# Loading of later x tiles split between an indirect gather on the Pool queue and a small plain DMA on the Activation queue, with the transpose moved later in each tile

A Trainium2 kernel in raw Bass, reviewed for correctness before it was run.

## The reference

~~~python
import numpy as np
import jax
import jax.numpy as jnp
def _softmax(x, axis=-1):
    return jax.nn.softmax(x, axis=axis)
def _gelu(x):
    return jax.nn.gelu(x, approximate=True)
def _silu(x):
    return jax.nn.silu(x)
def _sigmoid(x):
    return jax.nn.sigmoid(x)
def _layernorm(x, axis=-1, eps=1e-05):
    m = jnp.mean(x, axis=axis, keepdims=True)
    v = jnp.var(x, axis=axis, keepdims=True)
    return (x - m) / jnp.sqrt(v + eps)
def _scatter_add(tgt, idx, src, axis=0):
    return tgt.at[idx].add(src)
def _segment_sum(src, seg, n):
    return jax.ops.segment_sum(src, seg, n)
kernel_name = 'mk_rec_standalone_d1_rec_r8_19b5a3'
def setup_inputs(seed: int=0):
    np.random.seed(seed)
    _w = jnp.asarray
    def _rec_inputs():
        import jax
        import jax.numpy as jnp
        _rk = jax.random.key(seed)
        r_x = 7.22013e-05 + 1.00017 * jax.random.normal(jax.random.fold_in(_rk, 1), (2048, 32, 64), jnp.float32)
        return r_x
    r_x = _rec_inputs()
    def _L0_rec_setup():
        import jax, jax.numpy as jnp
        import numpy as np
        from itertools import combinations
        NUM_FIELDS = 32
        INPUT_DIM = 64
        BATCH = 512
        PAIRS = np.array(list(combinations(range(NUM_FIELDS), 2)), dtype=np.int32)
        key = jax.random.key(seed)
        k1, k2 = jax.random.split(key)
        x = jax.random.normal(k1, (BATCH, NUM_FIELDS, INPUT_DIM), dtype=jnp.float32)
        W = jax.random.normal(k2, (PAIRS.shape[0], INPUT_DIM, INPUT_DIM), dtype=jnp.float32) * 0.05
        return {'x': x, 'W': W}
    _L0_rec_all = _L0_rec_setup()
    _L0_rec_in = {k: v for k, v in _L0_rec_all.items() if k in ('W',)}
    del _L0_rec_all
    return {'r_x': r_x, 'L0_rec_W': _L0_rec_in['W']}
def reference(r_x, L0_rec_W):
    import jax
    import jax.numpy as jnp
    def _L0_rec_ref(x, W):
        import jax, jax.numpy as jnp
        import numpy as np
        from itertools import combinations
        NUM_FIELDS = 32
        INPUT_DIM = 64
        BATCH = 512
        PAIRS = np.array(list(combinations(range(NUM_FIELDS), 2)), dtype=np.int32)
        pi = jnp.asarray(PAIRS[:, 0])
        pj = jnp.asarray(PAIRS[:, 1])
        xi = x[:, pi, :]
        xj = x[:, pj, :]
        proj = jnp.einsum('bpd,pod->bpo', xi, W)
        return proj * xj
    y = _L0_rec_ref(r_x, L0_rec_W)
    return y
_drawn_inputs = setup_inputs
def setup_inputs(seed=0):
    import zlib
    import numpy as np
    out = dict(_drawn_inputs(seed))
    spreads = {}
    factors = {}
    for name, (base, spread) in spreads.items():
        noise = np.random.default_rng([zlib.crc32(name.encode()), seed]).standard_normal(out[name].shape)
        drawn = base * np.exp(spread * noise) if base else spread * noise
        out[name] = jnp.asarray(drawn.astype(out[name].dtype))
    for name, factor in factors.items():
        out[name] = (out[name] * factor).astype(out[name].dtype)
    return out
~~~

## The kernel before

This version passed the check below.

~~~python
from contextlib import ExitStack
import concourse.bass as bass
from concourse import mybir
F32 = mybir.dt.float32
ALU = mybir.AluOpType
ACT = mybir.ActivationFunctionType
P = 128
BANK = 512
UNIT = 2 * BANK
TURN_BEFORE = 10
LOAD_BEFORE = 3
WARM_UP = 16
MERGED = [[0, 1], [2, 3], [4, 5, 6], [7, 8, 9, 10]]
DMA_SCRATCH = 1024
def pair_index(i, j, fields):
    return i * (2 * fields - i - 1) // 2 + (j - i - 1)
def plan(fields, dim):
    fit = UNIT // dim
    steps, groups = [], []
    for i in range(0, fields // 2, 2):
        cut = fit if fields - 1 - i > fit + fit // 2 else fit // 2
        groups.append([len(steps), len(steps) + 1])
        steps.append(([(i, i + 1, cut)], [(i + 1, i + 2, cut)]))
        steps.append(([(i, i + 1 + cut, fields - 1 - i - cut)], [(i + 1, i + 2 + cut, fields - 2 - i - cut)]))
    def whole(*of):
        return [(i, i + 1, fields - 1 - i) for i in of]
    groups += [[len(steps), len(steps) + 1], [len(steps) + 2, len(steps) + 3], [len(steps) + 4]]
    steps += [(whole(16), whole(17)), (whole(18), whole(19)), (whole(20), whole(21)), (whole(22), whole(23)),
              (whole(24, 30, 26, 28), whole(25, 29, 27))]
    return steps, groups
def w_columns(fields, dim):
    at, ends = {}, [0, 0]
    for i in range(fields - 1):
        at[i] = ends[i % 2]
        ends[i % 2] += (fields - 1 - i) * dim
    return at, ends
def place(segments, dim):
    at, places = 0, []
    for _, _, n in segments:
        if at % BANK + n * dim > BANK and n * dim <= BANK:
            at = -(-at // BANK) * BANK
        places.append(at)
        at += n * dim
    assert at <= UNIT
    return places
class Tile:
    def __init__(self, number, parity, half, last=False):
        self.number, self.parity, self.half, self.last = number, parity, half, last
        self.first = isinstance(number, int) and number == 0
def field_pair_project(nc, x, w, ident, out, fields, dim):
    batch = x.shape[0]
    tiles = batch // P
    steps, groups = plan(fields, dim)
    w_at, w_ends = w_columns(fields, dim)
    assert 2 * dim == P and fields == 32 and tiles % 2 == 0 and tiles >= 4
    assert all(2 * c == fields * dim for c in (UNIT,))
    whole_tile = list(range(TURN_BEFORE)) + ["turn"] + list(range(TURN_BEFORE, len(steps)))
    last_tile = list(range(len(steps)))
    per_tile = len(whole_tile) // 2
    assert len(whole_tile) % 2 == 0
    def items(tile):
        for n, item in enumerate(last_tile if tile.last else whole_tile):
            yield item, (1 + n) % 2, tile.number * per_tile + (1 + n) // 2
    pool_steps = [s for s in range(len(steps) - 1) if s % 3 != 2]
    group_of = {s: g for g, group in enumerate(groups) for s in group}
    def group_range(g):
        segments = [seg for s in groups[g] for unit in steps[s] for seg in unit]
        first = min(pair_index(i, j, fields) for i, j, _ in segments)
        assert sum(n for _, _, n in segments) == max(
            pair_index(i, j, fields) + n for i, j, n in segments) - first
        return first, sum(n for _, _, n in segments)
    slot_of = [next(k for k, merged in enumerate(MERGED) if g in merged) for g in range(len(groups))]
    slots = len(MERGED)
    slot_range = [(group_range(m[0])[0], sum(group_range(g)[1] for g in m)) for m in MERGED]
    ends = {s: max(w_at[i] + (j - i - 1 + n) * dim for i, j, n in steps[s][0]) for s in range(len(steps))}
    w_cuts = [0, BANK] + [ends[s] for s in range(0, 4)] + [ends[s] for s in (5, 7, 9, 11, 13, 15)] + [
        w_ends[1], w_ends[0]]
    assert w_cuts == sorted(set(w_cuts))
    def w_needed(segments):
        to = max(w_at[i] + (j - i - 1 + n) * dim for i, j, n in segments)
        return next(c for c in range(len(w_cuts) - 1) if w_cuts[c + 1] >= to)
    def every_tile(emit):
        for t in range(tiles):
            emit(Tile(t, t % 2, t // 2, last=t == tiles - 1))
    def each_tile(eng, emit):
        emit(Tile(0, 0, 0))
        with eng.Fori(0, (tiles - 2) // 2) as t:
            emit(Tile(2 * t + 1, 1, t))
            emit(Tile(2 * t + 2, 0, t + 1))
        emit(Tile(tiles - 1, 1, tiles // 2 - 1, last=True))
    with ExitStack() as ctx:
        def sb(name, shape, dt=F32):
            return ctx.enter_context(nc.sbuf_tensor(name, shape, dt))
        def sem(name):
            return ctx.enter_context(nc.semaphore(name))
        w_sb = sb("w_sb", [P, w_ends[0]])
        x_sb = [sb(f"x_sb{h}", [P, fields * dim]) for h in range(2)]
        x_t = [sb(f"x_t{h}", [P, fields // 2, P]) for h in range(2)]
        ident_sb = sb("ident_sb", [P, P])
        staged = [sb(f"staged{k}", [P, n * dim]) for k, (_, n) in enumerate(slot_range)]
        proj = [[ctx.enter_context(nc.psum_tensor(f"proj{b}{h}", [P, UNIT], F32)) for h in range(2)]
                for b in range(2)]
        ident_loaded = sem("ident_loaded")
        x_first_loaded = [sem(f"x_first_loaded{h}") for h in range(2)]
        x_second_loaded = sem("x_second_loaded")
        x_loaded = [sem(f"x_loaded{h}") for h in range(2)]
        w_loaded = [sem(f"w_loaded{c}") for c in range(len(w_cuts) - 1)]
        filled = [[sem(f"filled{b}{h}") for h in range(2)] for b in range(2)]
        emptied = [[sem(f"emptied{b}{h}") for h in range(2)] for b in range(2)]
        pool_scaled = [sem(f"pool_scaled{g}") for g in range(len(groups))]
        stored = [sem(f"stored{k}") for k in range(slots)]
        block = ctx.enter_context(nc.Block())
        def slot_free(eng, tile, k):
            if not tile.first:
                eng.wait_ge(stored[k], 16 * (tile.number + len(MERGED[k]) - 1))
        def staged_part(s, i, j, n):
            k = slot_of[group_of[s]]
            to = (pair_index(i, j, fields) - slot_range[k][0]) * dim
            return staged[k][:, to:to + n * dim]
        @block.sync
        def _(sp):
            def emit(tile):
                where = {item: (b, use) for item, b, use in items(tile)}
                fine = tile.first or tile.last
                for these in [[g] for g in range(len(groups))] if fine else MERGED:
                    k, g = slot_of[these[0]], these[-1]
                    first, n = group_range(these[0])[0], sum(group_range(h)[1] for h in these)
                    pooled = [h for h in these if any(s in pool_steps for s in groups[h])]
                    if pooled and these[0] == 0:
                        sp.wait_ge(pool_scaled[pooled[-1]], tile.number + 1)
                    b, use = where[groups[g][-1]]
                    sp.wait_ge(emptied[b][groups[g][-1] not in pool_steps], use + 1)
                    if pooled and these[0] > 0:
                        sp.wait_ge(pool_scaled[pooled[-1]], tile.number + 1)
                    at = (first - slot_range[k][0]) * dim
                    sp.dma_start(out[bass.ds(tile.number * P, P), first * dim:(first + n) * dim],
                                 staged[k][:, at:at + n * dim]).then_inc(stored[k], 16)
            half = fields * dim // 2
            sp.dma_start(x_sb[0][:, 0:half], x[0:P, 0:half]).then_inc(x_first_loaded[0], 16)
            sp.dma_start(w_sb[:, w_cuts[0]:w_cuts[1]], w[:, w_cuts[0]:w_cuts[1]]).then_inc(w_loaded[0], 16)
            sp.dma_start(x_sb[0][:, half:], x[0:P, half:]).then_inc(x_first_loaded[1], 16)
            for c in range(1, len(w_cuts) - 2):
                sp.dma_start(w_sb[:, w_cuts[c]:w_cuts[c + 1]], w[:, w_cuts[c]:w_cuts[c + 1]]
                             ).then_inc(w_loaded[c], 16)
            c = len(w_cuts) - 2
            sp.dma_start(w_sb[0:dim, w_cuts[c]:w_cuts[c + 1]], w[0:dim, w_cuts[c]:w_cuts[c + 1]]
                         ).then_inc(w_loaded[c], 16)
            sp.dma_start(x_sb[1][:], x[P:2 * P, :]).then_inc(x_second_loaded, 16)
            every_tile(emit)
            for k in range(slots):
                sp.wait_ge(stored[k], 16 * (tiles - 2 + 2 * len(MERGED[k])))
        @block.gpsimd
        def _(pool):
            def load_x(tile):
                _, b, use = list(items(Tile(tile.number - 1, 1 - tile.parity, None)))[-1]
                pool.wait_ge(emptied[b][1], use + 1)
                pool.wait_ge(pool_scaled[group_of[pool_steps[-1]]], tile.number)
                pool.dma_start(x_sb[1 - tile.parity][:], x[bass.ds((tile.number + 1) * P, P), :]
                              ).then_inc(x_loaded[1 - tile.parity], 16)
            def emit(tile):
                for item, b, use in items(tile):
                    if item == LOAD_BEFORE and not tile.first and not tile.last:
                        load_x(tile)
                    if item not in pool_steps:
                        continue
                    for i, j, n in steps[item][1]:
                        product = staged_part(item, i, j, n)
                        pool.wait_ge(emptied[b][1], use + 1)
                        last = nc.gpsimd.tensor_tensor(
                            product, product, x_sb[tile.parity][:, j * dim:(j + n) * dim], ALU.mult)
                    g = group_of[item]
                    if item == max(s for s in groups[g] if s in pool_steps):
                        last.then_inc(pool_scaled[g], 1)
            every_tile(emit)
        @block.scalar
        def _(act):
            act.dma_start(ident_sb[:], ident).then_inc(ident_loaded, 16)
            def turned_out(b, use, to):
                for h in range(2):
                    act.wait_ge(filled[b][h], use + 1)
                    nc.scalar.activation(x_t[to][:, h * (UNIT // P):(h + 1) * (UNIT // P), :].rearrange(
                        "p k b -> p (k b)"), proj[b][h][:], ACT.Copy).then_inc(emptied[b][h], 1)
            def emit(tile):
                for item, b, use in items(tile):
                    if item == "turn":
                        turned_out(b, use, 1 - tile.parity)
                    elif item in pool_steps:
                        (i, j, n), = steps[item][1]
                        k = slot_of[group_of[item]]
                        if item == min(s for s in pool_steps if slot_of[group_of[s]] == k):
                            slot_free(act, tile, k)
                        act.wait_ge(filled[b][1], use + 1)
                        nc.scalar.activation(staged_part(item, i, j, n), proj[b][1][:, 0:n * dim],
                                             ACT.Copy).then_inc(emptied[b][1], 1)
            turned_out(0, 0, 0)
            every_tile(emit)
        @block.tensor
        def _(pe):
            def turn(b, of, h):
                for n in range(UNIT // P):
                    k = h * (UNIT // P) + n
                    last = nc.tensor.transpose(proj[b][h][:, n * P:(n + 1) * P],
                                               x_sb[of][:, k * P:(k + 1) * P], ident_sb[:])
                last.then_inc(filled[b][h], 1)
            def pieces(segments):
                for (i, j, n), at in zip(segments, place(segments, dim)):
                    col, left = w_at[i] + (j - i - 1) * dim, n * dim
                    while left:
                        width = min(left, BANK - at % BANK)
                        yield i, col, at, width
                        at, col, left = at + width, col + width, left - width
            def project(tile, s, b, use):
                if tile.first:
                    for h in range(2):
                        pe.wait_ge(w_loaded[w_needed(steps[s][h])], 16)
                for h in range(2):
                    if not (tile.first and use == 0):
                        pe.wait_ge(emptied[b][h], use)
                    half = slice(h * dim, (h + 1) * dim)
                    for i, col, at, width in pieces(steps[s][h]):
                        last = nc.tensor.matmul(
                            proj[b][h][:, at:at + width], x_t[tile.parity][half, i // 2, :],
                            w_sb[half, col:col + width], start=True, stop=True)
                    last.then_inc(filled[b][h], 1)
            def emit(tile):
                for item, b, use in items(tile):
                    if item == "turn":
                        if tile.first:
                            pe.wait_ge(x_second_loaded, 16)
                        else:
                            pe.wait_ge(x_loaded[1 - tile.parity], 16 * (tile.half + tile.parity))
                        for h in range(2):
                            pe.wait_ge(emptied[b][h], use)
                            turn(b, 1 - tile.parity, h)
                    else:
                        project(tile, item, b, use)
            pe.wait_ge(ident_loaded, 16)
            for _ in range(WARM_UP):
                nc.tensor.transpose(proj[1][0][:, 0:P], ident_sb[:], ident_sb[:])
            for h in range(2):
                pe.wait_ge(x_first_loaded[h], 16)
                turn(0, 0, h)
            for h in range(2):
                pe.wait_ge(emptied[0][h], 1)
            each_tile(pe, emit)
        @block.vector
        def _(dve):
            def emit(tile):
                if tile.first:
                    for h in range(2):
                        dve.wait_ge(x_first_loaded[h], 16)
                for item, b, use in items(tile):
                    if item == "turn":
                        continue
                    k = slot_of[group_of[item]]
                    if item == groups[MERGED[k][0]][0]:
                        slot_free(dve, tile, k)
                    for h in range(2):
                        if h and item in pool_steps:
                            continue
                        dve.wait_ge(filled[b][h], use + 1)
                        segments = steps[item][h]
                        for (i, j, n), at in zip(segments, place(segments, dim)):
                            last = nc.vector.tensor_tensor(
                                staged_part(item, i, j, n), proj[b][h][:, at:at + n * dim],
                                x_sb[tile.parity][:, j * dim:(j + n) * dim], ALU.mult)
                        last.then_inc(emptied[b][h], 1)
            every_tile(emit)
def kernel(r_x, L0_rec_W):
    import numpy as np
    import concourse.bacc as bacc
    from concourse.bass_utils import run_bass_kernel_spmd
    batch, fields, dim = r_x.shape
    pairs = L0_rec_W.shape[0]
    w_turned = np.asarray(L0_rec_W).transpose(2, 0, 1).reshape(dim, pairs * dim)
    columns = [[], []]
    for i in range(fields - 1):
        first = pair_index(i, i + 1, fields) * dim
        columns[i % 2].append(w_turned[:, first:first + (fields - 1 - i) * dim])
    halves = [np.concatenate(c, axis=1) for c in columns]
    w = np.zeros((2 * dim, halves[0].shape[1]), np.float32)
    for h in range(2):
        w[h * dim:(h + 1) * dim, :halves[h].shape[1]] = halves[h]
    arrays = {
        "x_dram": np.ascontiguousarray(r_x).reshape(batch, fields * dim),
        "w_dram": w,
        "ident_dram": np.eye(P, dtype=np.float32),
    }
    nc = bacc.Bacc("TRN2", target_bir_lowering=False, num_devices=1,
                   dynamic_dma_scratch_size=DMA_SCRATCH)
    aps = [nc.dram_tensor(n, a.shape, F32, kind="ExternalInput").ap() for n, a in arrays.items()]
    out = nc.dram_tensor("out_dram", (batch, pairs * dim), F32, kind="ExternalOutput").ap()
    field_pair_project(nc, *aps, out, fields, dim)
    r = run_bass_kernel_spmd(nc, [arrays], core_ids=[0])
    return r.results[0]["out_dram"].reshape(batch, pairs, dim)
~~~

## The change

Tiles 2 to 15 of `x` now arrive in two parts. Pool issues an indirect gather whose row table marks partitions 12 to 19 as out of bounds, so those rows are skipped, and ScalarE's queue fetches those eight rows with an ordinary DMA into the same buffer. The TensorE transposes of the next tile move from before step 10 to before step 16, which gives both loads more time to land. TensorE waits for both load semaphores before it transposes.

~~~diff
--- before.py
+++ after.py
@@ -1,18 +1,21 @@
 from contextlib import ExitStack
 import concourse.bass as bass
 from concourse import mybir
 F32 = mybir.dt.float32
+U32 = mybir.dt.uint32
 ALU = mybir.AluOpType
 ACT = mybir.ActivationFunctionType
 P = 128
 BANK = 512
 UNIT = 2 * BANK
-TURN_BEFORE = 10
+TURN_BEFORE = 16
 LOAD_BEFORE = 3
 WARM_UP = 16
 MERGED = [[0, 1], [2, 3], [4, 5, 6], [7, 8, 9, 10]]
 DMA_SCRATCH = 1024
+SKIPPED = range(12, 20)
+NO_ROW = 1 << 20
 def pair_index(i, j, fields):
     return i * (2 * fields - i - 1) // 2 + (j - i - 1)
 def plan(fields, dim):
     fit = UNIT // dim
@@ -46,9 +49,9 @@
 class Tile:
     def __init__(self, number, parity, half, last=False):
         self.number, self.parity, self.half, self.last = number, parity, half, last
         self.first = isinstance(number, int) and number == 0
-def field_pair_project(nc, x, w, ident, out, fields, dim):
+def field_pair_project(nc, x, w, ident, rows, out, fields, dim):
     batch = x.shape[0]
     tiles = batch // P
     steps, groups = plan(fields, dim)
     w_at, w_ends = w_columns(fields, dim)
@@ -96,15 +99,18 @@
         w_sb = sb("w_sb", [P, w_ends[0]])
         x_sb = [sb(f"x_sb{h}", [P, fields * dim]) for h in range(2)]
         x_t = [sb(f"x_t{h}", [P, fields // 2, P]) for h in range(2)]
         ident_sb = sb("ident_sb", [P, P])
+        rows_sb = sb("rows_sb", [P, tiles], U32)
         staged = [sb(f"staged{k}", [P, n * dim]) for k, (_, n) in enumerate(slot_range)]
         proj = [[ctx.enter_context(nc.psum_tensor(f"proj{b}{h}", [P, UNIT], F32)) for h in range(2)]
                 for b in range(2)]
         ident_loaded = sem("ident_loaded")
+        rows_loaded = sem("rows_loaded")
         x_first_loaded = [sem(f"x_first_loaded{h}") for h in range(2)]
         x_second_loaded = sem("x_second_loaded")
         x_loaded = [sem(f"x_loaded{h}") for h in range(2)]
+        x_rest_loaded = [sem(f"x_rest_loaded{h}") for h in range(2)]
         w_loaded = [sem(f"w_loaded{c}") for c in range(len(w_cuts) - 1)]
         filled = [[sem(f"filled{b}{h}") for h in range(2)] for b in range(2)]
         emptied = [[sem(f"emptied{b}{h}") for h in range(2)] for b in range(2)]
         pool_scaled = [sem(f"pool_scaled{g}") for g in range(len(groups))]
@@ -145,8 +151,9 @@
             c = len(w_cuts) - 2
             sp.dma_start(w_sb[0:dim, w_cuts[c]:w_cuts[c + 1]], w[0:dim, w_cuts[c]:w_cuts[c + 1]]
                          ).then_inc(w_loaded[c], 16)
             sp.dma_start(x_sb[1][:], x[P:2 * P, :]).then_inc(x_second_loaded, 16)
+            sp.dma_start(rows_sb[:], rows).then_inc(rows_loaded, 16)
             every_tile(emit)
             for k in range(slots):
                 sp.wait_ge(stored[k], 16 * (tiles - 2 + 2 * len(MERGED[k])))
         @block.gpsimd
@@ -154,13 +161,18 @@
             def load_x(tile):
                 _, b, use = list(items(Tile(tile.number - 1, 1 - tile.parity, None)))[-1]
                 pool.wait_ge(emptied[b][1], use + 1)
                 pool.wait_ge(pool_scaled[group_of[pool_steps[-1]]], tile.number)
-                pool.dma_start(x_sb[1 - tile.parity][:], x[bass.ds((tile.number + 1) * P, P), :]
-                              ).then_inc(x_loaded[1 - tile.parity], 16)
+                to = tile.number + 1
+                nc.gpsimd.indirect_dma_start(
+                    x_sb[1 - tile.parity][:], None, x,
+                    bass.IndirectOffsetOnAxis(ap=rows_sb[:, to:to + 1], axis=0),
+                    bounds_check=batch - 1, oob_is_err=False).then_inc(x_loaded[1 - tile.parity], 16)
             def emit(tile):
                 for item, b, use in items(tile):
                     if item == LOAD_BEFORE and not tile.first and not tile.last:
+                        if tile.number == 1:
+                            pool.wait_ge(rows_loaded, 16)
                         load_x(tile)
                     if item not in pool_steps:
                         continue
                     for i, j, n in steps[item][1]:
@@ -179,10 +191,20 @@
                 for h in range(2):
                     act.wait_ge(filled[b][h], use + 1)
                     nc.scalar.activation(x_t[to][:, h * (UNIT // P):(h + 1) * (UNIT // P), :].rearrange(
                         "p k b -> p (k b)"), proj[b][h][:], ACT.Copy).then_inc(emptied[b][h], 1)
+            def load_skipped(tile):
+                _, b, use = list(items(Tile(tile.number - 1, 1 - tile.parity, None)))[-1]
+                act.wait_ge(emptied[b][1], use + 1)
+                act.wait_ge(pool_scaled[group_of[pool_steps[-1]]], tile.number)
+                row = (tile.number + 1) * P
+                act.dma_start(x_sb[1 - tile.parity][SKIPPED.start:SKIPPED.stop, :],
+                              x[row + SKIPPED.start:row + SKIPPED.stop, :]
+                              ).then_inc(x_rest_loaded[1 - tile.parity], 16)
             def emit(tile):
                 for item, b, use in items(tile):
+                    if item == LOAD_BEFORE and not tile.first and not tile.last:
+                        load_skipped(tile)
                     if item == "turn":
                         turned_out(b, use, 1 - tile.parity)
                     elif item in pool_steps:
                         (i, j, n), = steps[item][1]
@@ -227,9 +249,11 @@
                     if item == "turn":
                         if tile.first:
                             pe.wait_ge(x_second_loaded, 16)
                         else:
-                            pe.wait_ge(x_loaded[1 - tile.parity], 16 * (tile.half + tile.parity))
+                            loads = tile.half + 1 if tile.parity else tile.half
+                            pe.wait_ge(x_loaded[1 - tile.parity], 16 * loads)
+                            pe.wait_ge(x_rest_loaded[1 - tile.parity], 16 * loads)
                         for h in range(2):
                             pe.wait_ge(emptied[b][h], use)
                             turn(b, 1 - tile.parity, h)
                     else:
@@ -280,16 +304,20 @@
     halves = [np.concatenate(c, axis=1) for c in columns]
     w = np.zeros((2 * dim, halves[0].shape[1]), np.float32)
     for h in range(2):
         w[h * dim:(h + 1) * dim, :halves[h].shape[1]] = halves[h]
+    rows = np.arange(batch, dtype=np.uint32).reshape(-1, P).T.copy()
+    rows[SKIPPED.start:SKIPPED.stop] = NO_ROW
     arrays = {
         "x_dram": np.ascontiguousarray(r_x).reshape(batch, fields * dim),
         "w_dram": w,
         "ident_dram": np.eye(P, dtype=np.float32),
+        "rows_dram": rows,
     }
     nc = bacc.Bacc("TRN2", target_bir_lowering=False, num_devices=1,
                    dynamic_dma_scratch_size=DMA_SCRATCH)
-    aps = [nc.dram_tensor(n, a.shape, F32, kind="ExternalInput").ap() for n, a in arrays.items()]
+    aps = [nc.dram_tensor(n, a.shape, U32 if a.dtype == np.uint32 else F32, kind="ExternalInput").ap()
+           for n, a in arrays.items()]
     out = nc.dram_tensor("out_dram", (batch, pairs * dim), F32, kind="ExternalOutput").ap()
     field_pair_project(nc, *aps, out, fields, dim)
     r = run_bass_kernel_spmd(nc, [arrays], core_ids=[0])
     return r.results[0]["out_dram"].reshape(batch, pairs, dim)
~~~

## The check

The check is the build for the chip, then a run in the instruction-level simulator with its race detector on. The run must end, and the outputs must be finite and agree with the reference within bounds. The ways it can end:

A. it passes
B. a data race: two accesses to the same memory (SBUF, PSUM or DRAM) that nothing orders, a PSUM bank conflict among them
C. a semaphore race: a wait that different increments can meet, or an increment or clear that is not ordered with a wait and can change what the wait sees
D. deadlock or hang: instructions wait on each other for ever, whether the build finds the cycle, the simulator stops, or the run times out
E. NaN or inf turns up in an output or on the way
F. wrong values: finite, but they differ from the reference by more than the check allows
G. a read of memory that was never written or still holds another tile's data, or an access out of bounds
H. the build refuses the kernel: no space, an operand or instruction that the hardware rules do not allow, or a check of the builder such as low-precision accumulation
I. the chip stops the program with an error

## The review, before the run

**Two writers of `x_sb[1 - tile.parity]` (least trusted).** The gather's destination is the full `x_sb[1 - tile.parity][:]`. ScalarE's DMA writes `[SKIPPED.start:SKIPPED.stop, :]`, partitions 12 to 19 of the same tensor, and no semaphore orders the two.

They are disjoint only because `rows[SKIPPED.start:SKIPPED.stop] = NO_ROW` puts 1048576 against `bounds_check=batch - 1` = 2047 with `oob_is_err=False`. If skipped rows leave their destination untouched, and the race detector follows the bytes really written, all is well. A detector that takes the gather's whole destination pattern would report a race. The code cannot settle this.

**Index table.** `np.arange(batch).reshape(-1, P).T` gives `rows[p, t] = 128t + p`, shape [128, 16], matching `rows_sb`. The column used is `tile.number + 1`, from 2 to 15. Pool waits for `rows_loaded` at tile 1, and later gathers follow in program order. The argument order `x, w, ident, rows` matches `arrays`.

The sentinel times a row of 2048 elements is 2^31 elements (2^33 bytes). This could matter only if the check came after a 32-bit multiplication rather than on the index.

**Reuse of x_sb.** The load in tile t overwrites tile t-1's data.
- DVE's last read is step 20, at n=21, so b=0 and use=11(t-1)+11. Both issuers wait for `emptied[0][1]` at use+1.
- Pool's last read is step 19. Both wait for `pool_scaled[9]` at t, which has one increment per finished tile.
- PE's transposes of that buffer ran in tile t-2 and precede DVE's reads through `filled`.

The new ScalarE waits therefore cover the same readers as Pool's.

**Load counts.** An odd tile 2h+1 loads `x_sb[0]`, its (h+1)th load. An even tile 2h loads `x_sb[1]`, its hth load. `loads` gives exactly these values and equals the old `half + parity`. Both `x_loaded` and `x_rest_loaded` rise by 16 per load for tiles 1 to 14, and only those tiles wait on them; tile 0 uses `x_second_loaded`, and tile 15 has no turn. DVE and Pool reach the new data only through PE's later `filled` increments, so they inherit both waits.

**Moved turn.** There are 21 steps plus the turn, so 22 items and 11 uses per bank pair. The turn sits at n=16, b=1. The next use of b=1 is n=18, in the same tile, where PE waits for both `emptied[1][h]`. ScalarE's write of `x_t[1 - parity]` is thus ordered before tile t+1's matmuls. Earlier readers of that `x_t` half precede the turn in PE order. SP's `where` is computed from `items`, so its bank and use values follow the move.

**Deadlock.** `load_skipped` waits only for tile t-1's work on DVE and Pool. That work needs ScalarE copies issued earlier, and stores that do not depend on tile t's item 3. No cycle was found.

**Semaphore ordering.** Increments of `emptied` from ScalarE and DVE stay serialized, because PE waits for each use before refilling. Successive loads on one load semaphore are separated by a full round of consumption.

**Space.** `w_sb` takes 64 KiB, `x_sb` 16, `x_t` 16, `ident_sb` 0.5 and `staged` 124. That is 220.5 KiB plus 64 bytes for `rows_sb` and 1 KiB of descriptor scratch, within the 224 KiB per partition in the Trainium skill's SBUF page. PSUM still uses all eight banks, as before.

**Operand rules.** The gather is issued from GpSimd, where the Trainium skill's DMA page places indirect transfers. Nothing is cast. The eight-row DMA starts at partition 12, which is a DMA destination rather than an engine operand. The gather names 128 rows of 8 KiB, the same shape as the old plain load, so the small descriptor scratch is only a mild doubt.

**Numerics and uninitialised reads.** The arithmetic is unchanged. Partitions 12 to 19 are rewritten every tile and waited for, so no stale row should reach PE, DVE or Pool.

Chances: A 58, B 24, C 2, D 2, E 1, F 4, G 3, H 5, I 1.

Forecast: A

## The result

The version failed with a data race.

~~~text
RaceCondition: Single-core race (core 0)
WRITE(x_sb0) without proper synchronization with prior op WRITE(x_sb0) that updates x_rest_loaded0 to 16, but this WRITE only waited on x_rest_loaded0 >= 0. Both are SDMA packets (numbered per (queue, engine) ring, over the whole run, in the order their producers registered them): prior is packets on HWDGE queue of Activation (qActDynamicHW) engines 0,1,2,3,4,5,6,7 (#1 on engine 0); current is packets on SWDGE queue 0 (qPoolDynamic) engines 0,1,2,3,4,5,6,7,8,9,10,11,12,13,14,15 (#0 on engine 0): different DMA queues, and nothing but a waited semaphore orders packets across queues. Remedy: wait [cut]
Prior Instruction I-872 : ACT DMACopy wait:S[pool_scaled9]>=1 out=[dt.float32@x_sb0_set+24576:[[2048, 8], [1, 2048]]] in=[dt.float32@x_dram_set+548864:[[2048, 8], [1, 2048]]] queue=qActDynamicHW mode=Copy oob_is_err=True cce_op=AluOpType.bypass single_packet=False ant_dge_precooked=True  update:S[x_rest_loaded0]+=16
Current Instruction I-344 :  PL DMACopy out=[dt.float32@x_sb0_set:[[2048, 128], [1, 2048]]] in=[dt.float32@x_dram_set:[[2048, 2048], [1, 2048]], dt.uint32@rows_sb_set+2:[[16, 128], [1, 1]], R[Pool_val_2047_342]] queue=qPoolDynamic mode=Copy oob_is_err=False cce_op=AluOpType.bypass single_packet=False ant_dge_precooked=False  update:S[x_loaded0]+=16
~~~

## The repair

A later version passed the same check. Against the failing version:

~~~diff
--- before.py
+++ after.py
@@ -8,8 +8,9 @@
 P = 128
 BANK = 512
 UNIT = 2 * BANK
-TURN_BEFORE = 16
+TURN_BEFORE = 18
 LOAD_BEFORE = 3
+GATHER_BEFORE = 4
 WARM_UP = 16
 MERGED = [[0, 1], [2, 3], [4, 5, 6], [7, 8, 9, 10]]
 DMA_SCRATCH = 1024
@@ -163,13 +164,14 @@
                 pool.wait_ge(emptied[b][1], use + 1)
                 pool.wait_ge(pool_scaled[group_of[pool_steps[-1]]], tile.number)
                 to = tile.number + 1
+                pool.wait_ge(x_rest_loaded[1 - tile.parity], 16 * (to // 2))
                 nc.gpsimd.indirect_dma_start(
                     x_sb[1 - tile.parity][:], None, x,
                     bass.IndirectOffsetOnAxis(ap=rows_sb[:, to:to + 1], axis=0),
                     bounds_check=batch - 1, oob_is_err=False).then_inc(x_loaded[1 - tile.parity], 16)
             def emit(tile):
                 for item, b, use in items(tile):
-                    if item == LOAD_BEFORE and not tile.first and not tile.last:
+                    if item == GATHER_BEFORE and not tile.first and not tile.last:
                         if tile.number == 1:
                             pool.wait_ge(rows_loaded, 16)
                         load_x(tile)
~~~

## Which parts matter

Each of these was run through the same check:

- only the part of the repair at lines 11 to 13 (from `TURN_BEFORE = 16`) of the failing version: failed with a data race, as before
- only the part of the repair at lines 166 to 166 (from `nc.gpsimd.indirect_dma_start(`) of the failing version: passed the check

## Why

Two DMAs write `x_sb[1 - tile.parity]` in each tile that loads ahead, and nothing orders them. `load_skipped`, on ScalarE's queue, writes `x_sb[1 - tile.parity][SKIPPED.start:SKIPPED.stop, :]`. `load_x`, on Pool, issues the gather with destination `x_sb[1 - tile.parity][:]`, which names all 128 partitions, 12 to 19 included.

The message can be placed by arithmetic. The prior write reads `x_dram` at element 548864, which is 268 rows of 2048, and 268 = (1 + 1)·128 + 12. It is therefore the load issued in tile 1, and its wait `pool_scaled9>=1` agrees. Its destination offset 24576 is 12·2048, with 8 rows: partitions 12 to 19 of `x_sb0`. The current write takes its indices from `rows_sb_set+2`, column `to` = 2, so it is the gather of the same tile. Its `out` is `[[2048, 128], [1, 2048]]`, the whole buffer.

Both issuers make the same two waits, on `emptied[b][1]` and on `pool_scaled`. These hold each load behind the previous readers of the buffer. They do not hold one load behind the other. `x_rest_loaded` is waited for only by PE, before the turn, so Pool issues its gather having seen `x_rest_loaded0 >= 0`, as the message says. One DMA is on Activation's HWDGE queue and the other on Pool's SWDGE queue, and the message states that only a waited semaphore orders packets across queues.

The row table is what was meant to keep the writers apart: `rows[SKIPPED.start:SKIPPED.stop] = NO_ROW` with `bounds_check=batch - 1`. That separation lives in data, not in the destination pattern, and it did not satisfy the detector.

The line that removes the report is `pool.wait_ge(x_rest_loaded[1 - tile.parity], 16 * (to // 2))`. The run with that line alone passed, with the turn still before step 16 and the gather still before step 3.

The counts fit:
- Odd tile 2h+1 has `to` = 2h+2 and waits for 16·(h+1), the (h+1)th small load of `x_sb[0]`.
- Even tile 2h has `to` = 2h+1 and waits for 16·h, the hth small load of `x_sb[1]`.

The opposite direction was already ordered. The next small load of a buffer waits for work of a tile whose data PE transposed after `x_loaded` had risen, so the earlier gather had landed. The new wait adds no cycle, because ScalarE's load does not wait for the gather of its own tile.

`TURN_BEFORE = 18` does not touch the race: the run with only the changes at lines 11 to 13 failed as before. Using `GATHER_BEFORE` in `emit` moves the gather one step later and adds no wait for the small load to land; it was not run alone, and the passing part did without it.

Whether the wait cures or silences depends on the skipped rows. With the wait, the gather runs after the small load and the outputs were right. The right rows 12 to 19 can come only from the small load, since their table entries are out of bounds. So the simulator's gather leaves those partitions unchanged, and the conflict lies in the declared range rather than in bytes that changed. The wait gives that overlap a real order, but the final values still rest on the bounds check skipping those rows. How the detector computes the gather's range internally is inferred from the printed `out`.

## On a chip

Nothing shown says what a chip does to the destination of a gather row that fails the bounds check. If such a row is simply not written, the two DMAs touch different partitions and the missing order does no harm. If something were written there, partitions 12 to 19 could depend on which DMA landed last, because the Trainium skill's DMA page gives the waited completion semaphore as the ordering a kernel author has between two DMAs; the repair, which puts the gather last, would not save that case.

## The review in hindsight

The review named the cause, put it first as the least trusted place, and chose another letter. It wrote that "no semaphore orders the two" and that "A detector that takes the gather's whole destination pattern would report a race", which is what happened. "The code cannot settle this" was fair about how the detector treats the gather; the step that went wrong is the weighting after it, 58 for A and 24 for B.

A pass needed the detector to credit the contents of `rows_sb`, and nothing shown supported that. The code did settle the rest: the destination `x_sb[1 - tile.parity][:]` overlaps partitions 12 to 19, the separation exists only in table values loaded at run time and the bounds check on them, and Pool has no `wait_ge` on `x_rest_loaded`. An overlap in declared destinations with no wait was the stronger ground.

"Reuse of x_sb" correctly proves both loads safe against earlier readers, but that says nothing about one load against the other. Its load counts and its deadlock and space findings fit the passing run, which kept those parts and added only the wait.

## What to carry to other kernels

When one buffer's load is split between two DMA queues, check the two writers against each other as well as each against the buffer's readers. If their destination patterns in SBUF overlap, as in this kernel, and only index values or a bounds check keep them apart, expect the race detector to object. Put a wait on the first DMA's completion semaphore before the second is issued, with the count worked out per buffer, and check separately that the second DMA leaves the first one's bytes alone. Moving the issue or the consumer by some steps does not by itself make one DMA wait for the other to land.
